# A change to a kernel

A Trainium2 kernel in raw Bass. Each change is traced through the code before it is run; then its result is given, and at the end why.

## The inputs

From the reference program:

~~~python
kernel_name = 'mk_recurrent_d4_jaxref_r8_cec5b2'
~~~

The reference program's inputs, by name, type and shape:

~~~text
L0_attn_x: float32 [4, 512, 128]
L0_attn_gamma: float32 [128]
L0_attn_Wq: float32 [128, 1024]
L0_attn_Wkv: float32 [128, 128]
L0_attn_q_scale: float32 [64]
L0_attn_k_scale: float32 [64]
L0_attn_null_kv: float32 [2, 2, 64]
L0_attn_Wout: float32 [1024, 128]
L0_ffn_Wg: float32 [8, 128]
L0_ffn_bg: float32 [8]
L0_ffn_bias: float32 [8]
L0_ffn_W1: float32 [8, 512, 128]
L0_ffn_b1: float32 [8, 512]
L0_ffn_W2: float32 [8, 128, 512]
L0_ffn_b2: float32 [8, 128]
L0_ffn_Ws1: float32 [512, 128]
L0_ffn_bs1: float32 [512]
L0_ffn_Ws2: float32 [128, 512]
L0_ffn_bs2: float32 [128]
L1_attn_Wq: float32 [16, 128, 64]
L1_attn_Wk: float32 [16, 128, 64]
L1_attn_Wv: float32 [16, 128, 64]
L1_attn_Wo: float32 [16, 64, 128]
L1_attn_bq: float32 [16, 64]
L1_attn_bk: float32 [16, 64]
L1_attn_bv: float32 [16, 64]
L1_attn_bo: float32 [128]
L1_ffn_gate_w: float32 [128, 8]
L1_ffn_gate_b: float32 [8]
L1_ffn_sw1: float32 [1, 128, 256]
L1_ffn_sb1: float32 [1, 256]
L1_ffn_sw2: float32 [1, 128, 128]
L1_ffn_sb2: float32 [1, 128]
L1_ffn_rw1: float32 [8, 128, 256]
L1_ffn_rb1: float32 [8, 256]
L1_ffn_rw2: float32 [8, 128, 128]
L1_ffn_rb2: float32 [8, 128]
L2_attn_ln_g: float32 [128]
L2_attn_ln_b: float32 [128]
L2_attn_m1_Win: float32 [128, 256]
L2_attn_m1_Wconv: float32 [128, 4]
L2_attn_m1_bconv: float32 [128]
L2_attn_m1_Wx: float32 [128, 36]
L2_attn_m1_Wdt: float32 [4, 128]
L2_attn_m1_bdt: float32 [128]
L2_attn_m1_Alog: float32 [128, 16]
L2_attn_m1_Dp: float32 [128]
L2_attn_m1_Wout: float32 [128, 64]
L2_attn_m2_Win: float32 [128, 256]
L2_attn_m2_Wconv: float32 [128, 4]
L2_attn_m2_bconv: float32 [128]
L2_attn_m2_Wx: float32 [128, 36]
L2_attn_m2_Wdt: float32 [4, 128]
L2_attn_m2_bdt: float32 [128]
L2_attn_m2_Alog: float32 [128, 16]
L2_attn_m2_Dp: float32 [128]
L2_attn_m2_Wout: float32 [128, 64]
L2_ffn_Wqkv: float32 [6, 128, 3072]
L2_ffn_q_scale: float32 [6, 64]
L2_ffn_k_scale: float32 [6, 64]
L2_ffn_Wo: float32 [6, 1024, 128]
L2_ffn_ln_g: float32 [6, 128]
L2_ffn_ln_b: float32 [6, 128]
L2_ffn_W1: float32 [6, 128, 682]
L2_ffn_b1: float32 [6, 682]
L2_ffn_W2: float32 [6, 341, 128]
L2_ffn_b2: float32 [6, 128]
L3_attn_qkv_weights: float32 [128, 384]
L3_ffn_gate_w: float32 [128, 8]
L3_ffn_w1: float32 [8, 128, 512]
L3_ffn_w2: float32 [8, 512, 128]
~~~

## The kernel

This version passes the check below. Parts that the changes do not touch are left out, as marked.

~~~python
import numpy as np
import concourse.bass as bass
from concourse import mybir
from contextlib import ExitStack
ALU = mybir.AluOpType
ACT = mybir.ActivationFunctionType
F32 = mybir.dt.float32
BF16 = mybir.dt.bfloat16
U32 = mybir.dt.uint32
AX_X = mybir.AxisListType.X
P = 128
BATCH, SEQ, D = 4, 512, 128
TILES = SEQ // P
NT = BATCH * TILES
HEADS, DH = 16, 64
PAIRS = HEADS // 2
LN_EPS = 1e-5
EXPERTS = 8
CREDIT = 4
# ... lines 20 to 27 left out
    def sb(name, shape, dt=F32):
        return stack.enter_context(nc.sbuf_tensor(f"{tag}_{name}", shape, dt))
# ... lines 30 to 42 left out
        self.eng, self.sem, self.n = eng, semaphore, 0
    def done(self, ins):
        self.n += 1
        ins.then_inc(self.sem, 1)
# ... lines 47 to 55 left out
        sb, sem, _ = scope(nc, stack, "load")
# ... lines 57 to 73 left out
def norm_stage(g, tag):
    nc = g.nc
    with ExitStack() as stack:
        sb, sem, _ = scope(nc, stack, tag)
# ... lines 78 to 85 left out
        turned = sem("turned")
# ... lines 87 to 89 left out
        def _(dve):
# ... lines 91 to 98 left out
            for n in range(NT):
                nc.vector.tensor_scalar(g.xn[:, n], g.x[:, n], mv[:, n, 0:1], rstd[:, n:n + 1],
                                        ALU.subtract, ALU.mult).then_inc(xn_ready, 1)
# ... lines 102 to 106 left out
        def _(pe):
            for b in range(BATCH):
# ... lines 109 to 114 left out
                ins.then_inc(turned, 1)
        @block.scalar
        def _(act):
            for b in range(BATCH):
                act.wait_ge(turned, b + 1)
                nc.scalar.copy(g.xnT[:, b * SEQ:(b + 1) * SEQ], g.ps[:, b % 2]).then_inc(copied, 1)
class Softmax:
    def __init__(self, g, sb, sem, steps, keys, q, k, v, mask, collect, copier):
        self.g, self.nc, self.steps = g, g.nc, steps
        self.keys = keys
        self.q, self.k, self.v = q, k, v
        self.mask = mask
        self.collect = collect
        self.copier = copier
# ... lines 129 to 139 left out
        self.turned = sem("turned")
        self.copied = sem("copied")
        self.pv_done = sem("pv_done")
        self.collected = sem("collected")
# ... lines 144 to 150 left out
    def pe_scores(self, pe, b, n):
        if n >= self.steps:
            return
        nc, nk, mask = self.nc, self.keys(n), self.mask(n)
        s = self.banks(n % 3)
        pe.wait_ge(self.probs_ready, self.at(b, max(n - (1 if nk > 512 else 2), 0)))
        for c0 in range(0, nk, 512):
            c1 = min(c0 + 512, nk)
# ... lines 159 to 166 left out
    def pe_turn(self, pe, b, n):
# ... lines 168 to 170 left out
        for c, c0, rows in self.chunks(n):
# ... lines 172 to 175 left out
        ins.then_inc(self.turned, 1)
    def pe_pv(self, pe, b, n):
# ... lines 178 to 180 left out
        pe.wait_ge(self.collected, self.at(b, n - 1))
        chunks = self.chunks(n)
        for c, c0, rows in chunks:
# ... lines 184 to 204 left out
    def copy_turned(self, eng, copy, b, n):
        eng.wait_ge(self.turned, self.at(b, n + 1))
        eng.wait_ge(self.pv_done, self.at(b, n - 1))
        bank, nk = self.banks(3 + n % 2), self.keys(n)
        full, rows = nk // P * P, nk % P
# ... lines 210 to 225 left out
    def probabilities(self, act, b, n):
        if n < self.steps:
            nk = self.keys(n)
            act.wait_ge(self.negmax_ready, self.at(b, n + 1))
            act.wait_ge(self.turned, self.at(b, max(n - 2, 0)))
# ... lines 231 to 242 left out
    def pool(self, pool, b):
        for n in range(self.steps):
            nk = self.keys(n)
            pool.wait_ge(self.rinv_ready, self.at(b, n + 1))
            self.nc.gpsimd.tensor_tensor(self.p[:, n % 3, 0:nk], self.p[:, n % 3, 0:nk],
                                         self.rinv[:, n:n + 1].broadcast_to([P, nk]), ALU.mult).then_inc(self.scaled, 1)
class PairSoftmax:
    TURN_BANK, TURN_BANKS, PV_BANK = 4, 3, 7
    def __init__(self, g, sb, sem, units, keys, lane, q, k, v, mask_before, mask_after, collect, collector, every, copiers):
        self.g, self.nc, self.units = g, g.nc, units
        self.keys, self.lane = keys, lane
        self.q, self.k, self.v = q, k, v
        self.mask_before, self.mask_after = mask_before, mask_after
        self.collect, self.collector, self.every = collect, collector, every
        self.copiers = copiers
# ... lines 258 to 268 left out
        self.turned = sem("turned")
        self.copied = (sem("copied0"), sem("copied1"))
        self.pv_done = sem("pv_done")
        self.collected = sem("collected")
    def at(self, b, k):
        return CREDIT + b * self.units + k
    def at2(self, b, k):
        return CREDIT + b * 2 * self.units + k
# ... lines 277 to 294 left out
    def pe_scores(self, pe, b, n):
# ... lines 296 to 305 left out
        after = self.mask_after(n) if self.mask_after is not None else None
        m0 = nk - after[2] if after is not None else nk
        for i, (c0, c1) in enumerate(pieces):
# ... lines 309 to 311 left out
        if after is not None:
            spread, mask, width = after
# ... lines 314 to 320 left out
    def pe_turn(self, pe, b, n):
# ... lines 322 to 329 left out
        for h in range(2):
# ... lines 331 to 336 left out
            ins.then_inc(self.turned, 1)
    def pe_pv(self, pe, b, n):
# ... lines 339 to 342 left out
        pe.wait_ge(self.collected, self.at(b, n // self.every * self.every))
# ... lines 344 to 366 left out
    def copy_turned(self, eng, copy, b, n, h):
        if n < 0:
            return
        eng.wait_ge(self.turned, self.at2(b, 2 * n + h + 1))
        eng.wait_ge(self.pv_done, self.at(b, n - 1))
        full = min(self.chunks(n), 4) * P
        ins = copy(self.pT[:, n % 2, h, 0:full], self.g.ps[:, self.turn_bank(n, h), 0:full])
# ... lines 374 to 389 left out
    def probabilities(self, act, b, n):
        if n < self.units:
            act.wait_ge(self.negmax_ready, self.at(b, n + 1))
            act.wait_ge(self.turned, self.at2(b, 2 * max(n - 2, 0)))
# ... lines 394 to 399 left out
    def scalar(self, act, b):
        self.probabilities(act, b, 0)
        self.probabilities(act, b, 1)
        for n in range(self.units + 1):
            self.probabilities(act, b, n + 2)
            if n < self.units:
                for h in range(2):
                    if self.copiers[h] == "act":
                        self.copy_turned(act, self.nc.scalar.copy, b, n, h)
            if n >= 1 and self.collector == "act":
                self.collect(act, b, n - 1)
    def pool(self, pool, b):
        for n in range(self.units):
            nk = self.keys(n)
            pool.wait_ge(self.rinv_ready, self.at(b, n + 1))
            self.nc.gpsimd.tensor_tensor(self.p[:, n % 3, :, 0:nk], self.p[:, n % 3, :, 0:nk],
                                         self.rinv[:, n].unsqueeze(2).broadcast_to([P, 2, nk]),
                                         ALU.mult).then_inc(self.scaled, 1)
PIECE = 256
class OutProduct:
    def __init__(self, g, sb, sem, oT, wo):
        self.g, self.nc, self.oT, self.wo = g, g.nc, oT, wo
        self.s_ready = sem("s_ready")
        self.s_copied = sem("s_copied")
    def tensor(self, pe, b):
        nc, g = self.nc, self.g
        for t in range(TILES):
            pe.wait_ge(self.s_copied, CREDIT + b * TILES + t - 1)
            for c in range(PAIRS):
                ins = nc.tensor.matmul(g.ps[:, t % 2, 0:D], self.oT[:, c, t * P:(t + 1) * P], self.wo[:, c],
                                       start=(c == 0), stop=(c == PAIRS - 1))
            ins.then_inc(self.s_ready, 1)
        pe.wait_ge(self.s_copied, CREDIT + (b + 1) * TILES)
def l0_attn_stage(g):
    nc = g.nc
# ... lines 435 to 441 stand in the diff
        wq = sb("wq", [P, HD])
        wkv = sb("wkv", [P, 2 * DH])
        wo = sb("wo", [P, PAIRS, D])
        gamma = sb("gamma", [P, 1])
        qks = sb("qks", [P, 3])
        null_kv = sb("null_kv", [NULLS, 2 * DH])
# ... lines 448 to 452 left out
        xb = sb("xb", [P, KC * P])
        qb = sb("qb", [P, SEQ])
        kraw = sb("kraw", [P, KC, DH])
# ... lines 456 to 470 stand in the diff
        pre = once("pre")
        zeroed = once("zeroed")
# ... lines 473 to 485 left out
        sq_ready = sem("sq_ready")
        sq_summed = sem("sq_summed")
# ... lines 488 to 511 stand in the diff
            start_counts(sp, sem)
            w = g.w
            for dst, src in ((null_kv[:, 0:DH], w["L0_attn_null_kv"][0]),
                             (null_kv[:, DH:2 * DH], w["L0_attn_null_kv"][1]), (gamma[:], w["L0_attn_gamma"]),
                             (wkv[:], w["L0_attn_Wkv"]), (wq[:], w["L0_attn_Wq"]), (wo[:], w["L0_attn_Wout"])):
                sp.dma_start(dst, src).then_inc(loaded, 16)
# ... lines 518 to 525 stand in the diff
            for n in range(NT):
                ch.done(nc.vector.bn_stats(stats[:, n], g.xn[:, n]))
            ch.join()
            for n in range(NT):
                ch.done(nc.vector.bn_aggr(mv[:, n], stats[:, n]))
            ch.join()
# ... lines 532 to 539 stand in the diff
                nc.vector.tensor_scalar(xg[:, n], g.xn[:, n], mv[:, n, 0:1], rstd[:, n:n + 1],
                                        ALU.subtract, ALU.mult).then_inc(xg_ready, 1)
            assert ch.n == NK_STEPS, ch.n
            with dve.Fori(0, BATCH) as b:
                ch = Chain(dve, dve_step)
                dve.sem_clear(dve_step)
# ... lines 546 to 552 stand in the diff
                ch.done(nc.vector.tensor_reduce(ss[:, 0, 0:KC], ksq[:], AX_X, ALU.add))
                ch.join()
                nc.vector.tensor_scalar(ss[:, 0, 0:KC], ss[:, 0, 0:KC], 1e-24, None, ALU.max).then_inc(ss_ready, 1)
                def sum_squares(t):
                    for i in (2 * t, 2 * t + 1):
                        dve.wait_ge(sq_ready, CREDIT + b * Q + i + 1)
                        nc.vector.tensor_reduce(ss[:, 1 + t, 8 * (i % 2):8 * (i % 2) + 8],
                                                sq[:, i % 2].rearrange("p (h d) -> p h d", d=DH), AX_X,
                                                ALU.add).then_inc(sq_summed, 1)
                    dve.wait_ge(sq_summed, CREDIT + b * Q + 2 * t + 2)
                    nc.vector.tensor_scalar(ss[:, 1 + t], ss[:, 1 + t], 1e-24, None, ALU.max).then_inc(ss_ready, 1)
                def normalize(t):
                    dve.wait_ge(rn_ready, CREDIT + b * (TILES + 1) + t + 2)
                    dve.wait_ge(q_turned, CREDIT + b * Q + 2 * t - 2)
                    for i in (2 * t, 2 * t + 1):
                        hs = slice(8 * (i % 2), 8 * (i % 2) + 8)
                        nc.vector.tensor_tensor(
                            qn[:, t % 2, 512 * (i % 2):512 * (i % 2) + 512].rearrange("p (h d) -> p h d", d=DH),
                            g.ps[:, i % 4].rearrange("p (h d) -> p h d", d=DH),
                            rn[:, 1 + t, hs].unsqueeze(2).broadcast_to([P, 8, DH]), ALU.mult).then_inc(q_normed, 1)
                sum_squares(0)
                dve.wait_ge(rn_ready, CREDIT + b * (TILES + 1) + 1)
                for half in range(2):
                    nc.vector.tensor_tensor(kd[:, :, half], kraw[:],
                                            rn[:, 0, 0:KC].unsqueeze(2).broadcast_to([P, KC, DH]),
                                            ALU.mult).then_inc(kd_ready, 1)
# ... lines 579 to 589 left out
        def _(pool):
            pool.wait_ge(var_ready, 1)
            nc.gpsimd.tensor_tensor(rstd[:], mv[:, :, 1], g.neghalf[:, 0:NT], ALU.pow).then_inc(rstd_ready, 1)
            pool.wait_ge(zeroed, 1)
# ... lines 594 to 604 stand in the diff
                    nc.gpsimd.tensor_tensor(rn[:, j, 0:n], ss[:, j, 0:n], g.neghalf[:, 0:n], ALU.pow).then_inc(rn_ready, 1)
                at.pool(pool, b)
        @block.tensor
        def _(pe):
            pe.wait_ge(loaded, LOADED)
            pe.wait_ge(pre, NK_STEPS)
            for b in range(BATCH):
# ... lines 612 to 614 left out
                for t in range(TILES):
                    ins = nc.tensor.transpose(g.ps[:, b % 2, t * P:(t + 1) * P], xg[:, b * TILES + t], g.ident[:])
# ... lines 617 to 623 left out
            with pe.Fori(0, BATCH) as b:
                pe.wait_ge(xb_ready, CREDIT + 2 * b + 2)
                for t in range(KC):
                    ins = nc.tensor.matmul(at.banks(6)[:, t * P:(t + 1) * P], xb[:, t * P:(t + 1) * P], wkv[:],
                                           start=True, stop=(t > 0))
                    if t == 0:
                        nc.tensor.matmul(g.ps[:, 6, 0:P], g.ident[0:NULLS, :], null_kv[:], start=False, stop=True)
# ... lines 631 to 634 left out
                for t in range(KC):
                    ins = nc.tensor.transpose(at.banks(6)[:, t * P:(t + 1) * P], kd[:, t].rearrange("p a d -> p (a d)"), g.ident[:])
                ins.then_inc(k_turned, 1)
                for t in range(TILES):
                    for half in range(2):
                        i = 2 * t + half
                        pe.wait_ge(q_normed, CREDIT + b * Q + i + 1)
                        pe.wait_ge(q_copied, CREDIT + b * Q + i - 1)
                        for c in range(4):
                            ins = nc.tensor.transpose(g.ps[:, 4 + half, c * P:(c + 1) * P],
                                                      qn[:, t % 2, (4 * half + c) * P:(4 * half + c + 1) * P], g.ident[:])
# ... lines 646 to 651 left out
                pe.wait_ge(at.collected, at.at(b + 1, 0))
                op.tensor(pe, b)
        @block.scalar
        def _(act):
            act.wait_ge(loaded, LOADED)
            act.wait_ge(zeroed, 1)
# ... lines 658 to 661 left out
            with act.Fori(0, BATCH) as b:
                def copy_queries(t):
# ... lines 664 to 671 stand in the diff
                        act.wait_ge(q_ready, CREDIT + b * Q + i + 1)
                        act.wait_ge(sq_summed, CREDIT + b * Q + i - 1)
                        nc.scalar.activation(sq[:, i % 2], g.ps[:, i % 4], ACT.Square).then_inc(sq_ready, 1)
                    if t == 1:
                        act.wait_ge(k_turned, CREDIT + b + 1)
                        nc.scalar.activation(kT[:], at.banks(6)[:, 0:KC * P], ACT.Copy, scale=qks[:, 2:3]).then_inc(kT_ready, 1)
# ... lines 678 to 684 stand in the diff
    nc = g.nc
    HD = HEADS * DH
    QB = 64
    BLOCKS = SEQ // QB
    with ExitStack() as stack:
        sb, once, sem = scope(nc, stack, "l1a")
        wq, wk, wv = (sb(n, [P, HD]) for n in ("wq", "wk", "wv"))
        wo = sb("wo", [P, PAIRS, D])
        bq, bk = (sb(n, [P, PAIRS]) for n in ("bq", "bk"))
# ... lines 694 to 696 left out
        qz = sb("qz", [P, PAIRS, SEQ // QB, 2, QB])
        kT = sb("kT", [P, PAIRS, SEQ])
        v = sb("v", [P, TILES, HD])
        oT = sb("oT", [P, PAIRS, SEQ])
        loaded = once("loaded")
        bq_scaled = once("bq_scaled")
        zeroed = once("zeroed")
# ... lines 704 to 708 left out
        op = OutProduct(g, sb, sem, oT, wo)
        def collect(act, b, n):
            c, i = n // BLOCKS, n % BLOCKS
# ... lines 712 to 714 left out
            for hf in range(2):
                rows = slice(hf * DH, (hf + 1) * DH)
                ins = nc.scalar.copy(oT[rows, c, i * QB:(i + 1) * QB], g.ps[rows, 6 + n % 2, hf * QB:(hf + 1) * QB])
            ins.then_inc(at.collected, 1)
        at = Softmax(g, sb, sem, steps=PAIRS * BLOCKS, keys=lambda n: QB * (n % BLOCKS + 1),
                     q=lambda n: qz[:, n // BLOCKS, n % BLOCKS].rearrange("p h q -> p (h q)"),
                     k=lambda n, c0, c1: kT[:, n // BLOCKS, c0:c1],
                     v=lambda n, c, rows: v[0:rows, c, n // BLOCKS * P:(n // BLOCKS + 1) * P],
                     mask=lambda n: g.causal64[:], collect=collect, copier="dve")
        block = stack.enter_context(nc.Block())
        @block.sync
        def _(sp):
            start_counts(sp, sem)
            for dst, src in ((wq, "L1_attn_Wq"), (wk, "L1_attn_Wk"), (wv, "L1_attn_Wv"), (wo, "L1_attn_Wo"),
                             (bq, "L1_attn_bq"), (bk, "L1_attn_bk")):
                sp.dma_start(dst[:], g.w[src]).then_inc(loaded, 16)
            sp.dma_start(bv[:], g.w["L1_attn_bv"].partition_broadcast(P)).then_inc(loaded, 16)
            sp.dma_start(bo[:], g.w["L1_attn_bo"].partition_broadcast(P)).then_inc(loaded, 16)
        LOADED = 16 * 8
# ... lines 734 to 740 left out
        def _(pe):
            pe.wait_ge(loaded, LOADED)
            with pe.Fori(0, BATCH) as b:
                pe.wait_ge(xb_ready, CREDIT + b + 1)
                for i in range(2 * PAIRS):
                    w, c = (wq, wk)[i % 2], i // 2
                    pe.wait_ge(proj_copied, CREDIT + b * 2 * PAIRS + i - 1)
                    nc.tensor.matmul(g.ps[:, i % 2], w[:, c * P:(c + 1) * P], xb[:],
                                     start=True, stop=True).then_inc(proj_ready, 1)
                for i in range(2 * TILES):
                    t, half = i // 2, i % 2
# ... lines 752 to 754 left out
                pe.wait_ge(proj_copied, CREDIT + (b + 1) * 2 * PAIRS )
                pe.wait_ge(v_copied, CREDIT + (b + 1) * 2 * TILES)
                at.tensor(pe, b)
                pe.wait_ge(at.collected, at.at(b + 1, 0))
                op.tensor(pe, b)
        @block.vector
        def _(dve):
            dve.wait_ge(loaded, LOADED)
            nc.vector.tensor_scalar(bq[:], bq[:], DH ** -0.5, None, ALU.mult).then_inc(bq_scaled, 1)
            nc.vector.memset(at.p[:], 0.0)
            nc.vector.memset(qz[:], 0.0).then_inc(zeroed, 1)
            with dve.Fori(0, BATCH) as b:
                for i in range(2 * TILES):
                    t, half = i // 2, i % 2
                    dve.wait_ge(v_ready, CREDIT + b * 2 * TILES + i + 1)
                    cols = slice(half * 512, half * 512 + 512)
                    nc.vector.tensor_tensor(v[:, t, cols], g.ps[:, 2 + i % 2], bv[:, cols], ALU.add).then_inc(v_copied, 1)
                at.vector(dve, b)
                for t in range(TILES):
                    dve.wait_ge(op.s_ready, CREDIT + b * TILES + t + 1)
                    nc.vector.tensor_tensor(g.s[:, bass.ds(b * TILES + t, 1), :].rearrange("p a d -> p (a d)"),
                                            g.ps[:, t % 2, 0:D], bo[:], ALU.add).then_inc(op.s_copied, 1)
        @block.scalar
        def _(act):
            act.wait_ge(bq_scaled, 1)
            act.wait_ge(zeroed, 1)
            with act.Fori(0, BATCH) as b:
                for i in range(2 * PAIRS):
                    c = i // 2
                    act.wait_ge(proj_ready, CREDIT + b * 2 * PAIRS + i + 1)
# ... lines 785 to 793 left out
STATES, TAPS, DT_RANK, HALF = 16, 4, 4, D // 2
def l2_attn_stage(g):
    nc = g.nc
    PAD = TAPS - 1
    with ExitStack() as stack:
        sb, once, sem = scope(nc, stack, "l2a")
# ... lines 800 to 835 left out
        loaded = once("loaded")
# ... lines 837 to 870 left out
        LOADED = 16 * (2 * len(names) + 2)
# ... lines 872 to 885 left out
        def _(sp):
            start_counts(sp, sem)
            for u in range(2):
                for n in names:
                    dst = wdt[:, u] if n == "Wdt" else par[n.lower()][:, u]
                    sp.dma_start(dst, g.w[f"L2_m{u + 1}_{n}"]).then_inc(loaded, 16)
# ... lines 892 to 894 left out
        def _(pool):
            pool.wait_ge(var_ready, 1)
            nc.gpsimd.tensor_tensor(rstd[:], mv[:, :, 1], g.neghalf[:, 0:NT], ALU.pow).then_inc(rstd_ready, 1)
            def scan(b, u, ahead):
                for n in range(N):
                    pool.wait_ge(hc_ready, at(b, u, N, n + 1))
                    if n == 0:
                        pool.wait_ge(y_ready, at(b, u, 1, 0))
                        nc.gpsimd.tensor_tensor(ysum[:], hc[:, n % 2], zero[:].broadcast_to([P, SEQ]),
                                                ALU.add).then_inc(y_added, 1)
                    else:
                        pool.wait_ge(y_added, at(b, u, N, n))
                        nc.gpsimd.tensor_tensor(ysum[:], ysum[:], hc[:, n % 2], ALU.add).then_inc(y_added, 1)
# ... lines 908 to 911 left out
        def _(pe):
# ... lines 913 to 920 left out
            pe.wait_ge(loaded, LOADED)
# ... lines 922 to 938 left out
            def spread(b, u, n):
# ... lines 940 to 948 left out
            def scan(b, u, ahead):
# ... lines 950 to 959 left out
                for t in range(TILES):
                    c0 = t * D + u * HALF
# ... lines 962 to 971 left out
        def _(dve):
# ... lines 973 to 979 left out
            nc.vector.tensor_scalar(mv[:, :, 1], mv[:, :, 1], LN_EPS, None, ALU.add).then_inc(var_ready, 1)
            ch.done(nc.vector.memset(xp[:], 0.0))
            dve.wait_ge(loaded, LOADED)
# ... lines 983 to 986 left out
            for n in range(NT):
                nc.vector.tensor_scalar(hn[:, n], g.xn[:, n], mv[:, n, 0:1], rstd[:, n:n + 1],
                                        ALU.subtract, ALU.mult).then_inc(hn_ready, 1)
# ... lines 990 to 1108 left out
DEPTH, WINDOW, DI = 6, 32, int(D * 4 * 2 / 3)
def l2_ffn_stage(g):
    nc = g.nc
    HD = HEADS * DH
    QB = 64
    KW = WINDOW + QB
    QBS = P // QB
    QUAD = 4
    QUADS = PAIRS // QUAD
    PER = QBS * QUADS
# ... lines 1119 to 1125 left out
    with ExitStack() as stack:
        sb, once, sem = scope(nc, stack, "l2f")
# ... lines 1128 to 1146 left out
        qz = sb("qz", [P, PAIRS, 2, QBS, 2, QB])
        kT = sb("kT", [P, PAIRS, WINDOW + SEQ])
# ... lines 1149 to 1151 left out
        oT = sb("oT", [P, PAIRS, 2, P])
# ... lines 1153 to 1168 left out
        loaded = once("loaded")
# ... lines 1170 to 1195 left out
        turned = sem("turned")
# ... lines 1197 to 1307 left out
        def _(pe):
# ... lines 1309 to 1314 left out
            def project(it, t, k):
# ... lines 1316 to 1326 left out
                if k < 2:
                    x, rows, c0 = xsT[:, WINDOW + t * P:WINDOW + (t + 1) * P], P, k * HD
                else:
                    w = QBS * t + k - 2
                    x, rows, c0 = xsT[:, w * QB:w * QB + KW], KW, 2 * HD
# ... lines 1332 to 1389 left out
            def mix(it, t):
                if t is None:
                    return
                pe.wait_ge(oT_copied, at(it, 2 * STEPS2, 2 * PER * (t + 1)))
# ... lines 1394 to 1410 left out
            def turn_xn2(it, t):
# ... lines 1412 to 1414 left out
                nc.tensor.transpose(g.ps[:, 7, 0:P], xn2[:], g.ident[:]).then_inc(xn2_turned, 1)
# ... lines 1416 to 1470 left out
        def _(dve):
# ... lines 1472 to 1474 left out
            nc.vector.memset(kT[:], 0.0).then_inc(pad_ready, 1)
# ... lines 1476 to 1480 left out
            def heads(x):
# ... lines 1482 to 1500 left out
            def normalize(it, t, k):
# ... lines 1502 to 1504 left out
                nc.vector.tensor_tensor(heads(nrm[:, k]), heads(banks(2 * k, 2)),
                                        rn[:, k].unsqueeze(2).broadcast_to([P, HEADS, DH]), ALU.mult).then_inc(nrm_ready, 1)
# ... lines 1507 to 1515 left out
            def rotate(ch, it, t, k):
# ... lines 1517 to 1520 left out
                nc.vector.tensor_tensor(cosd[:, k], cosd[:, k], swp[:, k], ALU.add).then_inc(rotated, 1)
            def maxima(it, t, i):
# ... lines 1523 to 1526 left out
                nc.vector.tensor_reduce(negmax[:, QUAD * n:QUAD * (n + 1)],
                                        g.ps[:, 4, 0:QUAD * KW].rearrange("p (c k) -> p c k", k=KW),
                                        AX_X, ALU.max, negate=True).then_inc(negmax_ready, 1)
            def scale(it, t, i):
# ... lines 1531 to 1537 left out
                nc.vector.tensor_tensor(
                    p[:, n % 2], p[:, n % 2],
                    rinv[:, QUAD * n:QUAD * (n + 1)].unsqueeze(2).broadcast_to([P, QUAD, KW]), ALU.mult).then_inc(scaled, 1)
            def copy_probs(it, t, i):
# ... lines 1542 to 1544 left out
                dve.wait_ge(turned, at(it, STEPS2, n + 1))
                dve.wait_ge(pv_done, at(it, STEPS2, n - 1))
                nc.vector.tensor_copy(pT[:, n % 2].rearrange("p c q -> p (c q)"), g.ps[0:KW, 5]).then_inc(pT_copied, 1)
            def moments_of(ch, it, t):
# ... lines 1549 to 1557 left out
                nc.vector.tensor_scalar(mv[:, 1:2], mv[:, 1:2], LN_EPS, None, ALU.add).then_inc(moments, 1)
            def normalize_shifted(it, t):
# ... lines 1560 to 1562 left out
                nc.vector.tensor_scalar(xn2[:, 0:D // 2], yb[:, t, 0:D // 2], mv[:, 0:1], rstd[:],
                                        ALU.subtract, ALU.mult).then_inc(xn2_ready, 1)
                nc.vector.tensor_scalar(xn2[:, D // 2:D], g.ps[:, 7, 0:D // 2], mv[:, 0:1], rstd[:],
                                        ALU.subtract, ALU.mult).then_inc(xn2_ready, 1)
            def bias_hidden(it, t, hf):
                if t is None:
                    return
                dve.wait_ge(hid_ready, at(it, 2 * TILES, 2 * t + 2 - hf))
                nc.vector.tensor_tensor((ha, hg)[hf][:], g.ps[:, 7, 0:DI],
                                        b1[:, bass.ds(weight_slot(it), 1), hf * DI:(hf + 1) * DI].rearrange("p a c -> p (a c)"),
                                        ALU.add).then_inc((ha_ready, hg_ready)[hf], 1)
            def gate_hidden(it, t):
# ... lines 1575 to 1578 left out
                nc.vector.tensor_tensor(hh[:], ha[:], hg[:], ALU.mult).then_inc(hh_ready, 1)
            def feed_out(it, t):
# ... lines 1581 to 1583 left out
                nc.vector.tensor_tensor(yt[:], g.ps[:, 7, 0:D], yb[:, t], ALU.add).then_inc(yt_ready, 1)
                dve.wait_ge(yt_ready, at(it, TILES, t + 1))
                nc.vector.tensor_tensor(g.gate[:, bass.ds((it & (BATCH - 1)) * TILES + t, 1), :].rearrange("p a d -> p (a d)"),
                                        yt[:], b2[:, bass.ds(weight_slot(it), 1), :].rearrange("p a d -> p (a d)"),
                                        ALU.add).then_inc(y_ready, 1)
            def mix_out(it, t):
# ... lines 1590 to 1592 left out
                nc.vector.tensor_tensor(yb[:, t], yb[:, t], g.ps[:, 6, 0:D], ALU.add).then_inc(y_mixed, 1)
# ... lines 1594 to 1627 left out
        def _(act):
            act.wait_ge(pad_ready, 1)
            def shift_copies(it, t):
                if t is not None:
                    act.wait_ge(y_turned, at(it, TILES, t + 1))
                    c0 = WINDOW + t * P
                    nc.scalar.copy(xsT[0:64, c0:c0 + P], g.ps[0:64, 7, 0:P]).then_inc(xs_ready, 1)
                    nc.scalar.copy(xsT[64:P, c0 + 1:c0 + P + 1], g.ps[64:P, 7, 0:P]).then_inc(xs_ready, 1)
# ... lines 1636 to 1639 left out
            def copy_values(it, t, j):
                if t is not None:
                    act.wait_ge(projected, at(it, 4 * TILES, 4 * t + j + 3))
                    nc.scalar.copy(vw[:, (QBS * t + j) % (2 * QBS)], banks(2 * j, 2)[0:KW]).then_inc(v_copied, 1)
# ... lines 1644 to 1652 left out
            def copy_k(it, t):
                if t is not None:
                    act.wait_ge(qk_turned, at(it, 2 * TILES, 2 * t + 2))
                    nc.scalar.copy(kT[:, :, WINDOW + t * P:WINDOW + (t + 1) * P],
                                   banks(2, 2).rearrange("p (c q) -> p c q", c=PAIRS)).then_inc(k_copied, 1)
            def exps(ch, it, t, i):
# ... lines 1659 to 1662 left out
                act.wait_ge(turned, at(it, STEPS2, n - 1))
# ... lines 1664 to 1670 left out
            def copy_outputs(it, t, i):
# ... lines 1672 to 1676 left out
                for hf in range(2):
                    rows = slice(hf * DH, (hf + 1) * DH)
                    nc.scalar.copy(oT[rows, quad * QUAD:(quad + 1) * QUAD, t % 2, j * QB:(j + 1) * QB],
                                   g.ps[rows, 6].rearrange("p (c h q) -> p c h q", h=2, q=QB)[:, :, hf]).then_inc(oT_copied, 1)
# ... lines 1681 to 1690 left out
            def copy_hidden(it, t):
                if t is not None:
                    act.wait_ge(hh_turned, at(it, TILES, t + 1))
                    nc.scalar.copy(hT[:, 0:2], g.ps[:, 7, 0:2 * P].rearrange("p (c n) -> p c n", c=2)).then_inc(hT_ready, 1)
                    nc.scalar.copy(hT[0:CH[2][1], 2], g.ps[0:CH[2][1], 7, 2 * P:3 * P]).then_inc(hT_ready, 1)
# ... lines 1696 to 1716 left out
            act.wait_ge(y_ready, CREDIT + DEPTH * BATCH * TILES)
            nc.scalar.activation(g.gate[:], g.gate[:], ACT.Silu).then_inc(y_final, 1)
# ... lines 1719 to 1741 stand in the diff
        zeroed = once("zeroed")
        kF_product = once("kF_product")
# ... lines 1744 to 1746 left out
        xb_ready = sem("xb_ready")
        kT_ready = sem("kT_ready")
# ... lines 1749 to 1773 stand in the diff
        def _(sp):
            start_counts(sp, sem)
# ... lines 1776 to 1782 stand in the diff
            sp.wait_ge(kd_stored, 16 * BATCH)
            for b in range(BATCH):
                for h in range(HEADS):
                    sp.dma_start(kT_all[h * W:(h + 1) * W, b].rearrange("c (d m) -> c d m", d=W),
                                 kd[b, h * W:(h + 1) * W].rearrange("d c m -> c d m")).then_inc(kT_loaded, 16)
        @block.gpsimd
# ... lines 1789 to 1795 stand in the diff
            pe.wait_ge(loaded, 16 * 4)
            for b in range(BATCH):
# ... lines 1798 to 1803 stand in the diff
                for t in range(TILES):
                    ins = nc.tensor.matmul(g.ps[:, 6, t * P:(t + 1) * P], xb[:, t * P:(t + 1) * P], wv[:],
# ... lines 1806 to 1811 left out
                pe.wait_ge(summed, CREDIT + (b + 1) * GROUPS)
                for t in range(TILES):
                    ins = nc.tensor.transpose(g.ps[:, 5, t * P:(t + 1) * P], oT[:, t * P:(t + 1) * P], g.ident[:])
                ins.then_inc(o_turned, 1)
                pe.wait_ge(o_stored, CREDIT + b + 1)
        @block.vector
        def _(dve):
            for b in range(BATCH):
                dve.wait_ge(kF_product, b + 1)
# ... lines 1821 to 1827 stand in the diff
                dve.wait_ge(v_ready, CREDIT + b + 1)
                nc.vector.tensor_copy(v[:].rearrange("p t d -> p (t d)"), g.ps[:, 6]).then_inc(v_copied, 1)
                dve.wait_ge(q_copied, CREDIT + b + 1)
                for t in range(TILES):
# ... lines 1832 to 1839 stand in the diff
                nc.vector.tensor_copy(g.s[:, bass.ds(b * TILES, TILES), :].rearrange("p t d -> p (t d)"),
# ... lines 1841 to 1850 stand in the diff
        self.g, self.tag = g, tag
        self.E, self.HC, self.swiglu, self.biased, self.routing = experts, chunks, swiglu, biased, routing
        self.run()
    def run(self):
        g, nc = self.g, self.g.nc
        E, HC, swiglu, biased, routing = self.E, self.HC, self.swiglu, self.biased, self.routing
        HIN = 2 if swiglu else HC
# ... lines 1858 to 1861 left out
        with ExitStack() as stack:
# ... lines 1863 to 1902 left out
            PER = HIN if not swiglu else 1
# ... lines 1904 to 1907 left out
            def _(sp):
                start_counts(sp, sem)
                for dst, src in loads[2:] + loads[:2]:
                    sp.dma_start(dst[:], src).then_inc(loaded, 16)
# ... lines 1912 to 1925 left out
            def outputs(pe, b, e):
                pe.wait_ge(h_ready, CREDIT + b * NH + (e + 1) * PER)
# ... lines 1928 to 1958 left out
            def route(dve, b):
# ... lines 1960 to 1970 left out
                if routing == "sigmoid":
                    nc.vector.tensor_tensor(z[:], z[:], bg[:, 1].unsqueeze(1).broadcast_to([P, TILES, R]),
                                            ALU.add).then_inc(z_ready, 1)
# ... lines 1974 to 2011 left out
                nc.vector.tensor_tensor(rw[:, :, 0:R], pick[:, 0], pick[:, 1], ALU.add).then_inc(rw_ready, 1)
# ... lines 2013 to 2028 left out
            def _(dve):
                dve.wait_ge(loaded, 16 * len(loads))
                with dve.Fori(0, BATCH) as b:
# ... lines 2032 to 2038 left out
                    for e in range(E):
                        if swiglu:
# ... lines 2041 to 2043 left out
                            nc.vector.scalar_tensor_tensor(h[:, e % 2, 0], g.ps[:, (2 * e + 1) % 4],
                                                           b1[:, 2 * e + 1:2 * e + 2], sa[:, e % 2],
                                                           ALU.add, ALU.mult).then_inc(h_ready, 1)
# ... lines 2047 to 2121 left out
def rotary_constants():
    f = np.float32
    half = np.arange(0, DH, 2, dtype=f)
# ... lines 2125 to 2139 left out
def finish_stage(g, gate_tensor, last):
# ... lines 2141 to 2143 left out
    with ExitStack() as stack:
        sb, sem, _ = scope(nc, stack, tag)
# ... lines 2146 to 2150 left out
        def _(dve):
            nc.vector.tensor_tensor(g.s[:], g.s[:], gate_tensor[:], ALU.mult).then_inc(prod_done, 1)
            dve.wait_ge(prod_done, 1)
            nc.vector.tensor_tensor(g.x[:], g.x[:], g.s[:], ALU.add).then_inc(x_ready, 1)
# ... lines 2155 to 2160 left out
def four_gated_layers(nc, x_in, weights, consts, out):
    g = Ctx()
    g.nc, g.x_in, g.w, g.c, g.out, g.serial = nc, x_in, weights, consts, out, 0
    with ExitStack() as stack:
        def sb(name, shape, dt=F32):
            return stack.enter_context(nc.sbuf_tensor(name, shape, dt))
# ... lines 2167 to 2171 left out
        g.ident = sb("ident", [P, P])
        g.identb = sb("identb", [P, P], BF16)
        g.causal64 = sb("causal64", [P, 64], BF16)
        g.causal8 = sb("causal8", [P, 8], BF16)
        g.neghalf = sb("neghalf", [P, 64])
        g.ps = stack.enter_context(nc.psum_tensor("ps", [P, 8, 512], F32))
# ... lines 2178 to 2184 left out
        finish_stage(g, g.gate, k == 3)
def constants():
# ... lines 2187 to 2197 stand in the diff
        return w.reshape(-1, P, w.shape[-1]).transpose(1, 0, 2)
    def cols(v):
        return v.reshape(-1, P).T
    HD = HEADS * DH
# ... lines 2202 to 2211 left out
def kernel(**inputs):
# ... lines 2213 to 2216 left out
    def dram(name, a):
        a = np.ascontiguousarray(a)
        arrays[name] = a
        return nc.dram_tensor(name, a.shape, mybir.dt.from_np(a.dtype), kind="ExternalInput").ap()
    x = dram("x_dram", inputs["L0_attn_x"])
    weights = {n: dram(f"{n}_dram", a) for n, a in layouts({k: np.asarray(v) for k, v in inputs.items()}).items()}
    consts = {n: dram(f"{n}_const", a) for n, a in constants().items()}
    out = nc.dram_tensor("out_dram", (BATCH, SEQ, D), F32, kind="ExternalOutput").ap()
    four_gated_layers(nc, x, weights, consts, out)
    r = _run(nc, [arrays], core_ids=[0])
    return r.results[0]["out_dram"]
~~~

## The check

Each version is built for the chip and then run in the instruction-level simulator with its race detector on. The run must end, and the outputs must be finite and agree with the reference within bounds. A version can fail by a data race, a semaphore race, a deadlock, NaN or inf, wrong values, a read of memory that it has not written, or a refusal by the build. The simulator fills memory that was never written with NaN and refuses most reads of bytes that still belong to an earlier tile.

## Change 1, to the kernel above

~~~diff
--- before.py
+++ after.py
@@ -435,7 +435,7 @@
     HD = HEADS * DH
     SCALE = 8.0
     NULLS, PREFIX = 2, 64
-    QB = P // PAIRS
+    QB = P // HEADS
     KC = TILES + 1
     with ExitStack() as stack:
         sb, once, sem = scope(nc, stack, "l0a")
@@ -456,15 +456,12 @@
         ksq = sb("ksq", [P, KC, DH])
         kd = sb("kd", [P, KC, 2, DH])
         kT = sb("kT", [P, KC * P])
-        v = sb("v", [P, KC, DH])
+        v = sb("v", [P, KC, 2, DH])
         sq = sb("sq", [P, 2, 512])
         qn = sb("qn", [P, 2, HD])
         ss = sb("ss", [P, TILES + 1, HEADS])
         rn = sb("rn", [P, TILES + 1, HEADS])
-        qT = sb("qT", [P, SEQ // QB, PAIRS, QB])
-        spread = sb("spread", [P, P], BF16)
-        later = sb("later", [P, QB], BF16)
-        consts = sb("consts", [P, P + QB])
+        qz = sb("qz", [P, SEQ // QB, HEADS, QB])
         oT = sb("oT", [P, PAIRS, SEQ])
         loaded = once("loaded")
         dve_step = once("dve_step")
@@ -488,24 +485,23 @@
         q_normed = sem("q_normed")
         q_turned = sem("q_turned")
         q_copied = sem("q_copied")
-        p_zeroed = sem("p_zeroed")
         op = OutProduct(g, sb, sem, oT, wo)
         def collect(act, b, n):
             if n == 0:
                 act.wait_ge(op.s_ready, CREDIT + b * TILES)
             act.wait_ge(at.pv_done, at.at(b, n + 1))
-            nc.scalar.copy(oT[:, :, n * QB:(n + 1) * QB],
-                           g.ps[:, at.PV_BANK, 0:P].rearrange("p (c q) -> p c q", q=QB)).then_inc(at.collected, 1)
-        def lane(n, h):
-            return slice(h * DH, (h + 1) * DH)
+            for hf in range(2):
+                rows = slice(hf * DH, (hf + 1) * DH)
+                ins = nc.scalar.copy(oT[rows, :, n * QB:(n + 1) * QB],
+                                     g.ps[rows, 6 + n % 2, 0:P].rearrange("p (c h q) -> p c h q", h=2, q=QB)[:, :, hf])
+            ins.then_inc(at.collected, 1)
         free = PREFIX // QB
-        at = PairSoftmax(g, sb, sem, units=SEQ // QB, keys=lambda n: NULLS + max(QB * (n + 1), PREFIX), lane=lane,
-                         q=lambda n, h: qT[lane(n, h), n].rearrange("p c q -> p (c q)"),
-                         k=lambda n, h, c0, c1: kT[lane(n, h), c0:c1], v=lambda n, h, c: v[:, c],
-                         mask_before=None, mask_after=lambda n: None if n < free else (spread, later, QB),
-                         collect=collect, collector="act", every=1, copiers=("dve", "dve"))
+        at = Softmax(g, sb, sem, steps=SEQ // QB, keys=lambda n: NULLS + max(QB * (n + 1), PREFIX),
+                     q=lambda n: qz[:, n].rearrange("p h q -> p (h q)"), k=lambda n, c0, c1: kT[:, c0:c1],
+                     v=lambda n, c, rows: v[0:rows, c].rearrange("p a d -> p (a d)"),
+                     mask=lambda n: None if n < free else g.causal8[:], collect=collect, copier="dve")
         block = stack.enter_context(nc.Block())
-        LOADED = 16 * 12
+        LOADED = 16 * 10
         Q = 2 * TILES
         @block.sync
         def _(sp):
@@ -518,8 +514,6 @@
             for i, n in enumerate(("L0_attn_q_scale", "L0_attn_k_scale")):
                 for half in range(2):
                     sp.dma_start(qks[half * DH:half * DH + DH, i:i + 1], w[n]).then_inc(loaded, 16)
-            sp.dma_start(consts[:, 0:P], g.c["spread16"]).then_inc(loaded, 16)
-            sp.dma_start(consts[:, P:P + QB], g.c["later16"]).then_inc(loaded, 16)
         @block.vector
         def _(dve):
             ch = Chain(dve, pre)
@@ -532,8 +526,8 @@
             nc.vector.tensor_scalar(mv[:, :, 1], mv[:, :, 1], LN_EPS, None, ALU.add).then_inc(var_ready, 1)
             dve.wait_ge(loaded, LOADED)
             ch.done(nc.vector.tensor_scalar(qks[:, 2:3], qks[:, 0:1], qks[:, 1:2], SCALE, ALU.mult, ALU.mult))
-            nc.vector.tensor_copy(spread[:], consts[:, 0:P])
-            nc.vector.tensor_copy(later[:], consts[:, P:P + QB])
+            nc.vector.memset(at.p[:], 0.0)
+            nc.vector.memset(qz[:], 0.0)
             nc.vector.memset(xb[:], 0.0).then_inc(zeroed, 1)
             dve.wait_ge(rstd_ready, 1)
             for n in range(NT):
@@ -546,7 +540,8 @@
                 dve.wait_ge(kv_ready, CREDIT + b + 1)
                 kv = at.banks(6)[:, 0:KC * P].rearrange("p (t c) -> p t c", t=KC)
                 ch.done(nc.vector.tensor_copy(kraw[:], kv[:, :, 0:DH]))
-                ch.done(nc.vector.tensor_copy(v[:], kv[:, :, DH:2 * DH]))
+                for half in range(2):
+                    ch.done(nc.vector.tensor_copy(v[:, :, half], kv[:, :, DH:2 * DH]))
                 ch.join()
                 ch.done(nc.vector.tensor_tensor(ksq[:], kraw[:], kraw[:], ALU.mult))
                 ch.join()
@@ -594,11 +589,9 @@
             pool.wait_ge(xgT_ready, BATCH)
             with pool.Fori(0, BATCH) as b:
                 pool.wait_ge(q_ready, CREDIT + b * Q)
-                pool.wait_ge(at.turned, at.at2(b, 0))
                 nc.gpsimd.tensor_copy(xb[:, NULLS:NULLS + SEQ], g.xnT[:, bass.ds(b * SEQ, SEQ)]).then_inc(xb_ready, 1)
                 nc.gpsimd.tensor_copy(qb[:], xgT[:].rearrange("p t d -> p (t d)")[:, bass.ds(b * SEQ, SEQ)])\
                     .then_inc(xb_ready, 1)
-                nc.gpsimd.memset(at.p[:], 0.0).then_inc(p_zeroed, 1)
                 for j in range(TILES + 1):
                     n = KC if j == 0 else HEADS
                     pool.wait_ge(ss_ready, CREDIT + b * (TILES + 1) + j + 1)
@@ -664,8 +657,10 @@
                     for half in range(2):
                         act.wait_ge(q_turned, CREDIT + b * Q + 2 * t + half + 1)
                         steps = slice(t * P // QB, (t + 1) * P // QB)
-                        ins = nc.scalar.copy(qT[:, steps, 4 * half:4 * half + 4].rearrange("p i c q -> p c i q"),
-                                             g.ps[:, 4 + half].rearrange("p (c i q) -> p c i q", c=4, q=QB))
+                        for hf in range(2):
+                            rows = slice(hf * DH, (hf + 1) * DH)
+                            dst = qz[rows, steps, 8 * half:8 * half + 8].rearrange("p i (c h) q -> p h c i q", h=2)[:, hf]
+                            ins = nc.scalar.copy(dst, g.ps[rows, 4 + half].rearrange("p (c i q) -> p c i q", c=4, q=QB))
                         ins.then_inc(q_copied, 1)
                 for t in range(TILES):
                     for i in (2 * t, 2 * t + 1):
@@ -678,7 +673,6 @@
                     if t >= 1:
                         copy_queries(t - 1)
                 copy_queries(TILES - 1)
-                act.wait_ge(p_zeroed, CREDIT + b + 1)
                 at.scalar(act, b)
 NK_STEPS = 2 * NT + 1
 def l1_attn_stage(g):
@@ -1719,23 +1713,29 @@
 def l3_attn_stage(g):
     nc = g.nc
     W = D // HEADS
-    QB = P // HEADS
-    GROUP = 8
+    LANES = 4
+    PER = HEADS // LANES
+    QB = P // PER
+    BLOCKS = SEQ // QB
+    GROUP = 4
     M = SEQ // W
     with ExitStack() as stack:
         sb, once, sem = scope(nc, stack, "l3a")
         wq = sb("wq", [P, D])
-        heads = sb("heads", [P, HEADS])
+        consts = sb("consts", [P, PER + P + QB])
+        heads = consts[:, 0:PER]
+        spread = sb("spread", [P, P], BF16)
+        later = sb("later", [P, QB], BF16)
         wk = sb("wk", [P, D])
         wv = sb("wv", [P, D])
         kF = sb("kF", [P, BATCH, W, M])
         kT_all = sb("kT_all", [P, BATCH, SEQ])
         xb = sb("xb", [P, SEQ])
         qT = sb("qT", [P, SEQ])
-        qz = sb("qz", [P, SEQ // QB, HEADS, QB])
+        qz = sb("qz", [P, BLOCKS, PER, QB])
         kT = sb("kT", [P, SEQ])
         v = sb("v", [P, TILES, D])
-        own = sb("own", [P, 2, GROUP, HEADS, QB])
+        own = sb("own", [P, 2, GROUP, PER, QB])
         oT = sb("oT", [P, SEQ])
         kd = nc.dram_tensor("k_turn", (BATCH, P, W, M), F32).ap()
         loaded = once("loaded")
@@ -1749,25 +1749,38 @@
         q_ready = sem("q_ready")
         q_copied = sem("q_copied")
         qz_ready = sem("qz_ready")
+        p_zeroed = sem("p_zeroed")
+        owned = sem("owned")
         summed = sem("summed")
         o_turned = sem("o_turned")
         v_ready = sem("v_ready")
         v_copied = sem("v_copied")
         o_stored = sem("o_stored")
-        GROUPS = SEQ // QB // GROUP
+        GROUPS = BLOCKS // GROUP
         def collect(dve, b, n):
-            i, j = n // GROUP, n % GROUP
+            if n % 2 == 0:
+                return
+            i = n // 2
             dve.wait_ge(at.pv_done, at.at(b, n + 1))
-            nc.vector.tensor_tensor(own[:, i % 2, j], g.ps[:, 6 + n % 2, 0:P].rearrange("p (h q) -> p h q", q=QB),
-                                    heads[:].unsqueeze(2).broadcast_to([P, HEADS, QB]), ALU.mult).then_inc(at.collected, 1)
-            if j == GROUP - 1:
+            if i % GROUP == 0:
+                dve.wait_ge(summed, CREDIT + b * GROUPS + i // GROUP - 1)
+            nc.vector.tensor_tensor(own[:, i // GROUP % 2, i % GROUP],
+                                    g.ps[:, at.PV_BANK, 0:P].rearrange("p (h q) -> p h q", q=QB),
+                                    heads.unsqueeze(2).broadcast_to([P, PER, QB]), ALU.mult).then_inc(at.collected, 2)
+            if i % GROUP == GROUP - 1:
                 dve.wait_ge(at.collected, at.at(b, n + 1))
-                dve.wait_ge(o_turned, CREDIT + b)
-                nc.vector.tensor_reduce(oT[:, i * GROUP * QB:(i + 1) * GROUP * QB].rearrange("p (j q) -> p j q", q=QB),
-                                        own[:, i % 2].rearrange("p j h q -> p j q h"), AX_X, ALU.add).then_inc(summed, 1)
-        at = Softmax(g, sb, sem, steps=SEQ // QB, keys=lambda n: QB * (n + 1),
-                     q=lambda n: qz[:, n].rearrange("p h q -> p (h q)"), k=lambda n, c0, c1: kT[:, c0:c1],
-                     v=lambda n, c, rows: v[0:rows, c], mask=lambda n: g.causal8[:], collect=collect, copier="act")
+                if i == GROUP - 1:
+                    dve.wait_ge(o_turned, CREDIT + b)
+                nc.vector.tensor_reduce(oT[:, (i - GROUP + 1) * QB:(i + 1) * QB].rearrange("p (j q) -> p j q", q=QB),
+                                        own[:, i // GROUP % 2].rearrange("p j h q -> p j q h"), AX_X,
+                                        ALU.add).then_inc(summed, 1)
+        def lane(n, h):
+            return slice((2 * (n % 2) + h) * QB, (2 * (n % 2) + h + 1) * QB)
+        at = PairSoftmax(g, sb, sem, units=2 * BLOCKS, keys=lambda n: QB * (n // 2 + 1), lane=lane,
+                         q=lambda n, h: qz[lane(n, h), n // 2].rearrange("p h q -> p (h q)"),
+                         k=lambda n, h, c0, c1: kT[lane(n, h), c0:c1], v=lambda n, h, c: v[:, c, lane(n, h)],
+                         mask_before=None, mask_after=lambda n: (spread, later, QB),
+                         collect=collect, collector="dve", every=2, copiers=("dve", "act"))
         block = stack.enter_context(nc.Block())
         w = g.w["L3_attn_qkv_weights"]
         @block.sync
@@ -1776,7 +1789,7 @@
             sp.dma_start(wk[:], w[:, D:2 * D]).then_inc(loaded, 16)
             sp.dma_start(wv[:], w[:, 2 * D:3 * D]).then_inc(loaded, 16)
             sp.dma_start(wq[:], w[:, 0:D]).then_inc(loaded, 16)
-            sp.dma_start(heads[:], g.c["heads"]).then_inc(loaded, 16)
+            sp.dma_start(consts[:], g.c["fours"]).then_inc(loaded, 16)
             for b in range(BATCH):
                 sp.wait_ge(kF_ready, b + 1)
                 sp.dma_start(kd[b], kF[:, b]).then_inc(kd_stored, 16)
@@ -1789,7 +1802,9 @@
         def _(pool):
             with pool.Fori(0, BATCH) as b:
                 pool.wait_ge(v_ready, CREDIT + b)
+                pool.wait_ge(at.turned, at.at2(b, 0))
                 nc.gpsimd.tensor_copy(xb[:], g.xnT[:, bass.ds(b * SEQ, SEQ)]).then_inc(xb_ready, 1)
+                nc.gpsimd.memset(at.p[:], 0.0).then_inc(p_zeroed, 1)
                 at.pool(pool, b)
         @block.tensor
         def _(pe):
@@ -1798,6 +1813,7 @@
                 nc.tensor.matmul(g.ps[:, b], wk[:], g.xnT[:, b * SEQ:(b + 1) * SEQ],
                                  start=True, stop=True).then_inc(kF_product, 1)
             pe.wait_ge(kF_ready, BATCH)
+            pe.wait_ge(zeroed, 1)
             with pe.Fori(0, BATCH) as b:
                 pe.wait_ge(xb_ready, CREDIT + b + 1)
                 nc.tensor.matmul(g.ps[:, 4], wq[:], xb[:], start=True, stop=True).then_inc(q_ready, 1)
@@ -1821,7 +1837,8 @@
                 nc.vector.tensor_copy(kF[:, b], g.ps[:, b].rearrange("p (m c) -> p c m", c=W)).then_inc(kF_ready, 1)
             dve.wait_ge(kT_loaded, 16 * BATCH * HEADS)
             dve.wait_ge(loaded, 16 * 4)
-            nc.vector.memset(at.p[:], 0.0).then_inc(zeroed, 1)
+            nc.vector.tensor_copy(spread[:], consts[:, PER:PER + P])
+            nc.vector.tensor_copy(later[:], consts[:, PER + P:]).then_inc(zeroed, 1)
             with dve.Fori(0, BATCH) as b:
                 dve.wait_ge(at.scores_ready, at.at(b, 0))
                 nc.vector.tensor_copy(kT[:], kT_all[:, bass.ds(b, 1)].rearrange("p a n -> p (a n)")).then_inc(kT_ready, 1)
@@ -1832,8 +1849,8 @@
                     steps = slice(t * P // QB, (t + 1) * P // QB)
                     nc.vector.tensor_tensor(qz[:, steps],
                                             qT[:, t * P:(t + 1) * P].rearrange("p (i q) -> p i q", q=QB)
-                                            .unsqueeze(2).broadcast_to([P, P // QB, HEADS, QB]),
-                                            heads[:].unsqueeze(1).unsqueeze(3).broadcast_to([P, P // QB, HEADS, QB]),
+                                            .unsqueeze(2).broadcast_to([P, P // QB, PER, QB]),
+                                            heads.unsqueeze(1).unsqueeze(3).broadcast_to([P, P // QB, PER, QB]),
                                             ALU.mult).then_inc(qz_ready, 1)
                 at.vector(dve, b)
                 dve.wait_ge(o_turned, CREDIT + b + 1)
@@ -1841,10 +1858,10 @@
                                       g.ps[:, 5]).then_inc(o_stored, 1)
         @block.scalar
         def _(act):
-            act.wait_ge(zeroed, 1)
             with act.Fori(0, BATCH) as b:
                 act.wait_ge(q_ready, CREDIT + b + 1)
                 nc.scalar.activation(qT[:], g.ps[:, 4], ACT.Copy, scale=W ** -0.5).then_inc(q_copied, 1)
+                act.wait_ge(p_zeroed, CREDIT + b + 1)
                 at.scalar(act, b)
 class Mixture:
     def __init__(self, nc, g, tag, experts, chunks, swiglu, biased, routing):
@@ -2187,11 +2204,9 @@
     i = np.arange(P)
     def causal(n):
         return np.where(np.arange(n)[None] > i[:, None] % n, np.float32(-1e30), np.float32(0))
-    near = np.arange(16)[None]
-    spread16 = (i[:, None] % 64 == i[None] % 16).astype(np.float32)
-    later16 = np.where((near > i[:, None] % 64) & (i[:, None] % 64 < 16), np.float32(-1e30), np.float32(0))
-    heads = (i[:, None] // (D // HEADS) == np.arange(HEADS)[None]).astype(np.float32)
-    return {"ident": np.eye(P, dtype=np.float32), "causal64": causal(64), "causal8": causal(8), "spread16": spread16, "later16": later16, "heads": heads,
+    fours = np.concatenate([(i[:, None] // 8 % 4 == np.arange(4)[None]), (i[:, None] % 32 == i[None] % 32),
+                            np.where(np.arange(32)[None] > i[:, None] % 32, np.float32(-1e30), np.float32(0))], 1)
+    return {"ident": np.eye(P, dtype=np.float32), "causal64": causal(64), "causal8": causal(8), "fours": fours.astype(np.float32),
             **more_constants()}
 def layouts(a):
     def rows(w):
~~~

### Trace

1. Hunks in order.
 - L0 head: `QB` goes from 16 to 8.
 - L0 buffers: `v` becomes `[P, 5, 2, 64]`; `qT`, `spread`, `later`, `consts` go; `qz [P, 64, 16, 8]` comes.
 - L0 softmax: `p_zeroed` goes; `collect` is split by row half and reads banks `6 + n % 2`; `PairSoftmax` becomes `Softmax` with 64 steps; `LOADED` becomes 160.
 - L0 DMA and vector: two loads go; memsets of `at.p` and `qz` come; `v` is copied twice.
 - L0 pool and scalar: the wait on `at.turned`, the pool memset and the `p_zeroed` wait go; the query copy writes `qz` in halves.
 - L3 sizes: PER 4, QB 32, BLOCKS 16, GROUP 4; `consts [P, 164]`, bf16 `spread` and `later`; smaller `qz` and `own`.
 - L3 softmax: `p_zeroed` and `owned` added; `collect` rewritten with an increment of 2; `PairSoftmax` with 32 units in 32-row lanes.
 - L3 engines: one load renamed, pool memset with `p_zeroed`, PE wait on `zeroed`, DVE copies, `qz` product shapes.
 - Constants: `spread16`, `later16`, `heads` replaced by `fours`.

2. L0 load count. `sp` issues six loads in the tuple loop and 2 * 2 for `qks`, so ten. `LOADED = 16 * 10` matches. `assert ch.n == NK_STEPS` needs 2*16+1: 16 `bn_stats`, 16 `bn_aggr`, one `qks`; the new memsets bypass `ch`. It holds.

3. L0 query layout. Does each `qz` slot get the right head? A transposed chunk c of bank `4 + half` holds heads 2(4*half+c) in rows 0-63 and the next in rows 64-127. The destination `"p i (c h) q -> p h c i q"` at `[:, hf]` is [64, 4, 16, 8] and the source [64, 4, 16, 8] with i=16, q=8. For t=0, `steps` is 0:16; for t=3, 48:64. The parities match, and the two ACT accesses begin at partitions 0 and 64. Three free dimensions stay.

4. L0 unwritten half of `qz`. Rows of the other parity must be zero before a score matmul with K=128. `nc.vector.memset(qz[:], 0.0)` stands before the `xb` memset that carries `zeroed`. The PSUM page calls the queue strict FIFO; here the dependants are on other engines, behind the last memset's increment. `act.wait_ge(zeroed, 1)` precedes its copies, and PE consumes `qz` behind them. The zeros are never overwritten in later batches.

5. L0 product and collect. `kd` holds k in both halves, so `kT` does too, and zero rows cancel the other parity. `v[0:rows, c]` flattened is [rows, 128], giving 128 output rows. For hf=1 the copy takes rows 64-127 and odd heads into `oT[64:128, :, n*8:n*8+8]`: [64, 8, 8] on both sides. One `collected` increment per step; PE's `at(b, n - 1)` before step n means step n-2, the last user of bank `6 + n % 2`, has been collected. That closes on the two alternating banks.

6. L0 key counts. n=0..7: 66 keys, no mask; n=8: 74, mask on the last 8, rows `i % 8` = q, correct. n=63: 514 keys, two banks. Does bank 1 still hold a score? 63 % 3 = 0, so banks 0 and 1; the wait uses n-1 = 62, so steps 0..61 are exponentiated, and 61 used bank 1. Closed. The turned copy of step 63 is at `banks(4)`, banks 4 and 5; step 62 at bank 3 with 506 keys. The lines that handle a None mask, and a mask crossing column 512, are left out; the wait for `nk > 512` fits such a length but does not settle them.

7. L0 removed waits. The pool's `at.turned` wait ordered only the removed memset of `p`; `xb` and `qb` stay behind `q_ready, CREDIT + b * Q`. Are stale `p` columns read in batch 1? `copy_turned` separates `full` and `nk % P` rows and the chunks carry `rows`, so in the copy and in the PV product the partial chunk is cut to nk. The extra `ch.done` per batch is counted by `ch` itself and cleared at each trip. Banks 4, 5 and 6, 7 were read by ACT for `qz` and `kT`; the score matmul needs both, though its wait lines 646-651 are left out.

8. L3 constants. `fours` joins [128,4], [128,128], [128,32], 164 columns, equal to `PER + P + QB`. Loads number four, `16 * 4` still right. DVE waits on that before copying `spread` and `later`; `zeroed` is on the second copy and PE now waits for it before its loop. `heads` is read by DVE only, after the same wait. ACT needs no `zeroed` now, since `p_zeroed` guards `p`.

9. L3 lanes. Unit 0 uses partitions 0-31 and 32-63, unit 1 uses 64-95 and 96-127, unit 31 the last two with block 15. Is a start of 96 legal? The Trainium skill's TensorE page lists row and column positions 0/32/64/96. Each lane holds four heads of eight; `qz` multiplies by `i // 8 % 4 == h`, so rows of another head are zero. The mask is `spread` rows `i % 32 == j % 32` against `later`, summed over one 32-row lane: `later[j % 32]`, counted once provided the left-out mask lines slice by `lane`.

10. L3 stale probabilities. Key counts are 32, 32, 64, ..., 512, whole chunks are turned, so columns past nk must be zero. Pool waits `at2(b, 0)` = CREDIT + 64b, all earlier turns, then zeroes `p`; ACT waits `p_zeroed, CREDIT + b + 1` before the first exp. Within a batch a slot's keys only grow. Pool's own products of the last batch precede the turns waited on. Closed.

11. L3 PV and collect. `v[:, c, lane]` is [128, 32] into one quadrant pair per unit of bank 7. By the PSUM page a first matmul clears bits only on quadrants it writes, so unit 1 does not disturb unit 0. DVE collects at n=1, waiting `pv_done` for 2 units; PE's unit 2 waits `at(b, 2)`, unit 3 the same, unit 30 waits 30. The increment of 2 gives 2, 4, ..., 32. Does an increment of 2 break a rule? The skill says compute semaphores step by 1 in a summary list; but `n // self.every * self.every` expects the count to move by `every`. A small doubt remains about the build.

12. L3 `own` and `oT`. i=0..15, groups 0..3. Group k writes `own[k % 2]` after `summed` reaches b*4+k-1, i.e. reduce k-2. The reduce waits for `collected` at(b, n+1): n=7 gives 8, reached by the multiply at i=3. `oT` columns 0:128 at i=3, 384:512 at i=15. Overwriting last batch's `oT` waits `o_turned, CREDIT + b` at the first group; later groups follow on DVE. PE waits four sums.

13. L3 banks and cross-batch reuse. q lands in bank 4, v in bank 6, both now turn banks. `qz` is made on DVE after the `v` copy and after `q_copied`, so a PE that has `qz_ready` finds both free. Final transposes use bank 5: the last PV needs both copies, so the turn banks are read. `kT`, `v`, `qz` rewrites stand behind `o_turned` of the prior batch, even if `scores_ready` counts per lane.

14. Deadlock in L3? ACT does the exp of n+2, then the copy of (n, 1); DVE copies (n, 0) and collects. Of the collects, PE's unit 2 needs only collect(1), which needs `pv_done` of 2. No printed cycle; the order in `vector` and `tensor` is left out.

15. Weighing. No printed line gives a fault. The riskiest new access is the per-pair collect of bank 7, closed by `pe.wait_ge(self.collected, self.at(b, n // self.every * self.every))`. Residual risks are the None mask, partition 96 and the step of 2 at the build. The forecast is a pass.

Verdict before the run: it passes the check (chance of passing: 80 in 100).

### Result

The version passed the check. It also gave the right result on a Trainium2 chip.

## Why change 1 passed

A near version deadlocked:

~~~text
DeadlockException: Deadlock detected!
simulate(): machine quiescent with 27 timeline(s) still parked — deadlock:
  core 0 I-14582: parked on SemWait { wait: SyncWait { sync_type: semaphore, id: 103, ant_name: Some("l3a_kF_ready"), wait_mode: sem_ge_imm, wait_value: Some(1), wait_reg: None }, receive_overhead_ns: 0 }
  core 0 I-14684: parked on SemWait { wait: SyncWait { sync_type: semaphore, id: 121, ant_name: Some("l3a_rinv_ready"), wait_mode: sem_ge_reg, wait_value: None, wait_reg: Some("Pool_tmp_14681") }, receive_overhead_ns: 35 }
[cut]
~~~

From that version to this one:

~~~diff
--- before.py
+++ after.py
@@ -1810,9 +1810,9 @@
         def _(pe):
             pe.wait_ge(loaded, 16 * 4)
-            pe.wait_ge(zeroed, 1)
             for b in range(BATCH):
                 nc.tensor.matmul(g.ps[:, b], wk[:], g.xnT[:, b * SEQ:(b + 1) * SEQ],
                                  start=True, stop=True).then_inc(kF_product, 1)
             pe.wait_ge(kF_ready, BATCH)
+            pe.wait_ge(zeroed, 1)
             with pe.Fori(0, BATCH) as b:
                 pe.wait_ge(xb_ready, CREDIT + b + 1)
~~~

The easiest place to break was the new `pe.wait_ge(zeroed, 1)` in the L3 start-up. DVE now increments `zeroed` on the copy into `later`, behind `dve.wait_ge(kT_loaded, 16 * BATCH * HEADS)`. That wait depends on PE: the `kT_all` loads follow `sp.wait_ge(kd_stored, 16 * BATCH)`, each store follows `sp.wait_ge(kF_ready, b + 1)`, each `kF_ready` comes from a DVE copy behind `dve.wait_ge(kF_product, b + 1)`, and `kF_product` is incremented by PE's `wk[:]` matmuls.

In this version those four matmuls and `pe.wait_ge(kF_ready, BATCH)` come first, so the chain drains and `zeroed` arrives.

The near version put the wait before the matmuls. PE then waits for DVE and DVE for PE. The message shows `l3a_kF_ready` parked at value 1: likely `sp` at b = 0, since PE's own wait on that name asks for `BATCH`, which is 4. Pool's `l3a_rinv_ready` is likely a consequence. The PE and DVE parks are not in the printed part of the message.

The deciding rule comes from the code: a wait must not precede, on its own engine, work that its increment depends on. `zeroed` tells PE that `spread` and `later`, which its mask matmuls read, have been copied.

The trace in hindsight. The forecast was right. The step nearest to deciding it was step 8: `zeroed` is on the second copy and "PE now waits for it before its loop". It did not follow `zeroed` back through `kT_loaded`, `kd_stored` and `kF_ready` to PE's `kF_product`, so the ordering that the near version breaks was never tested. Step 14 tested for deadlock only inside the L3 loop.

Steps 6, 7, 9 and 14 leaned in part on left-out lines: the None mask, the score wait in 646-651, the mask slices, the order in `vector` and `tensor`.

The result settles step 11's doubt about the increment of 2 and step 9's about partition 96, for the build, the simulator and this chip run.

To carry over. When a change adds, on one engine, a wait for a semaphore that another engine increments, follow everything ahead of that increment back and check that none of it needs work that the waiting engine issues after the wait.
